# A change to a kernel

A Trainium2 kernel in raw Bass. Each change is traced through the code before it is run; then its result is given, and at the end why.

## The inputs

The reference program's inputs, by name, type and shape:

~~~text
L0_attn_a_x: float32 [4, 512, 256]
L0_attn_a_log_decay: float32 [16]
L0_attn_a_Wq: float32 [256, 256]
L0_attn_a_Wk: float32 [256, 256]
L0_attn_a_Wv: float32 [256, 256]
L0_attn_a_Wo: float32 [256, 256]
L0_attn_a_Wg1: float32 [256, 16]
L0_attn_a_Wg2: float32 [16, 256]
L0_attn_a_norm_w: float32 [256]
L0_attn_b_Wq: float32 [256, 256]
L0_attn_b_Wk: float32 [256, 64]
L0_attn_b_Wv: float32 [256, 64]
L0_attn_b_Wout: float32 [256, 256]
L0_ffn_gate_weight: float32 [32, 256]
L0_ffn_gate_up_proj: float32 [32, 192, 256]
L0_ffn_down_proj: float32 [32, 256, 96]
~~~

## The kernel

This version passes the check below. Parts that the changes do not touch are left out, as marked.

~~~python
from contextlib import ExitStack, contextmanager
import concourse.bass as bass
import numpy as np
from concourse import mybir
F32 = mybir.dt.float32
F32R = mybir.dt.float32r
I32 = mybir.dt.int32
U32 = mybir.dt.uint32
ALU = mybir.AluOpType
ACT = mybir.ActivationFunctionType
AX = mybir.AxisListType
P = 128
B, N, D = 4, 512, 256
TT = N // P
NT = B * TT
KD = D // P
H, HD = 16, 16
KV = 4
# ... lines 19 to 24 left out
QKV = D + 2 * KV * HD
# ... lines 26 to 65 left out
def loaded_parts(nc, ctx, name, shape):
    hi = ctx.enter_context(nc.sbuf_tensor(f"{name}_hi", shape, F32R))
    area = Area(nc, ctx, f"{name}_area", int(np.prod(shape[1:])))
    return Parts(hi, Placer(area, name).take("lo", shape, F32R)), Placer(area, name).take("raw", shape, F32)
# ... lines 70 to 75 left out
    def settle(self):
        self.eng.wait_ge(self.sem, self.base + self.n)
# ... lines 78 to 89 left out
def lightning(nc, X, ident, ps, d, routing, xs_dram, tables_loaded, first_loads, x_loaded):
# ... lines 91 to 99 left out
    with ExitStack() as ctx:
        signal = ctx.enter_context(signals(nc))
        def sb(n, shape, dt=F32):
            return ctx.enter_context(nc.sbuf_tensor(f"a_{n}", shape, dt))
# ... lines 104 to 211 left out
        def split_loaded(eng, loads, loaded):
            eng.wait_ge(loaded, 16 * len(loads))
            for w, raw, _ in loads:
                nc.scalar.copy(w.hi[:, :, :], raw[:, :, :]).then_inc(w_hi_done, 1)
        def split_rest(eng, loads, before):
            for i, (w, raw, _) in enumerate(loads):
                eng.wait_ge(w_hi_done, before + i + 1)
                nc.vector.tensor_tensor(w.lo[:, :, :], raw[:, :, :], w.hi[:, :, :].bitcast(F32),
                                        ALU.subtract).then_inc(w_lo_done, 1)
        @block.sync
        def _(sp):
            first_loads(sp, 0)
            sp.dma_start(ident[:, :], d["ident"]).then_inc(ident_loaded, 16)
            for _, raw, src in early:
                sp.dma_start(raw[:, :, :], src.rearrange("p (k n) -> p k n", k=KD)).then_inc(early_loaded, 16)
            for dst, src in consts:
                sp.dma_start(dst[:, :], src).then_inc(const_loaded, 16)
            for _, raw, src in late:
                sp.dma_start(raw[:, :, :], src.rearrange("p (k n) -> p k n", k=KD)).then_inc(late_loaded, 16)
# ... lines 231 to 377 left out
        def _(act):
# ... lines 379 to 443 left out
            for s in range(STEPS_AHEAD):
                project(s, 0, 0)
                if s == 1:
                    act.wait_ge(const_loaded, 16 * len(consts))
                    for h in range(H):
                        ins = nc.scalar.activation(decay[:, h, :], gap[:, :], ACT.Exp, scale=ld_heads[:, h:h + 1])
                    ins.then_inc(decay_raw, 1)
                    for m in range(KD):
                        nc.scalar.activation(q_decay[:, m, :], ahead[:, :], ACT.Exp, scale=ld_rows[:, m:m + 1])
                    act.wait_ge(k_left_done, 1)
                    nc.scalar.activation(k_decay[:, :], k_left[:, :], ACT.Exp)
                    nc.scalar.activation(chunk_decay[:, :], ld_rows[:, :], ACT.Exp,
# ... lines 456 to 463 left out
        def _(pool):
            def mask(u, b):
# ... lines 466 to 474 left out
                nc.gpsimd.tensor_tensor(q_mask[:, q % 2, :, :], src, rows, ALU.mult).then_inc(mask_ready, 1)
            def finish(n, q, b):
# ... lines 477 to 484 left out
                if q == 2 and exists(c - 1):
# ... lines 486 to 488 left out
                    nc.gpsimd.tensor_tensor(sq[:, :], og[:, (n - 1) % 2, :], og[:, (n - 1) % 2, :],
                                            ALU.mult).then_inc(sq_ready, 1)
# ... lines 491 to 518 left out
        def _(dve):
# ... lines 520 to 530 left out
            def decayed(n, b):
# ... lines 532 to 536 left out
                nc.vector.tensor_tensor(k_dec[:, n % 2, :].rearrange("p (h e) -> p h e", e=HD),
                                        k_tok[:, n, :].rearrange("p (h e) -> p h e", e=HD),
                                        k_decay[:, :, None].broadcast_to([P, H, HD]),
                                        ALU.mult).then_inc(dec_ready, 1)
                nc.vector.tensor_tensor(q_dec[:, n % 2, :, :], q_t[:, :, n * P:(n + 1) * P], q_decay[:, :, :],
                                        ALU.mult).then_inc(dec_ready, 1)
            def weigh(u, b):
                q = u % QUADS
                dve.wait_ge(score_ready, UNITS * b + u + 1)
                nc.vector.tensor_tensor(weights[:, q % 2, :, :],
                                        ps[:, bank_s + q % 2, :].rearrange("p (j c) -> p j c", j=4),
                                        decay[:, 4 * q:4 * q + 4, :], ALU.mult).then_inc(weight_ready, 1)
            def own_blocks(n, b):
# ... lines 550 to 556 left out
                ins = nc.vector.tensor_tensor(dst, ps[:, bank_kv, :].rearrange("p (m c) -> p m c", m=KD),
                                              diagonal[:, None, :].broadcast_to([P, KD, HH * PAD]), ALU.mult)
                ins.then_inc(outer_masked, 1)
            def next_state(n, b):
# ... lines 561 to 564 left out
                for m in range(KD):
                    ins = nc.vector.scalar_tensor_tensor(out=state[:, (n + 1) % 2, m, :], in0=state[:, n % 2, m, :],
                                                         scalar=chunk_decay[:, m:m + 1], in1=outer[:, m, :],
                                                         op0=ALU.mult, op1=ALU.add)
                ins.then_inc(state_ready, 1)
            def finish(n, q, b):
# ... lines 571 to 575 left out
                if q == 2 and exists(c - 3):
                    dve.wait_ge(y_ready, c - 2)
                    x = X[:, bass.ds(c - 3, 1), :]
                    nc.vector.tensor_tensor(x, x, ps[:, bank_y, D:2 * D][:, None, :], ALU.add).then_inc(y_added, 1)
                if q == 1 and exists(c - 1):
# ... lines 581 to 585 left out
                    nc.vector.tensor_tensor(og[:, (n - 1) % 2, :].rearrange("p (h e) -> p h e", e=HD), src,
                                            gate[:, (n - 1) % TT, :].rearrange("p (h e) -> p h e", e=HD),
                                            ALU.mult).then_inc(og_ready, 1)
                if q == 2 and exists(c - 2):
                    rows = og[:, n % 2, :].rearrange("p (h e) -> p h e", e=HD)
                    dve.wait_ge(rrms_ready, 2 * (c - 1))
                    nc.vector.tensor_tensor(rows, rows, rrms[:, :, None].broadcast_to([P, H, HD]),
                                            ALU.mult).then_inc(scaled, 1)
# ... lines 594 to 596 left out
                    nc.vector.tensor_tensor(og_norm[:, :], og[:, n % 2, :], norm_w[:, :], ALU.mult).then_inc(normed, 1)
                if q == 3 and exists(c - 1):
                    dve.wait_ge(sq_ready, c)
                    nc.vector.tensor_reduce(ss[:, :], sq[:, :].rearrange("p (h e) -> p h e", e=HD),
                                            AX.X, ALU.add).then_inc(ss_ready, 1)
# ... lines 602 to 604 left out
                    nc.vector.tensor_scalar(ms[:, :], ss[:, :], 1.0 / HD, 1e-5, ALU.mult, ALU.add).then_inc(ms_ready, 1)
# ... lines 606 to 641 left out
            nc.vector.tensor_scalar(k_left[:, :], ld_heads[:, :], left[:, 0:1], None,
                                    ALU.mult).then_inc(k_left_done, 1)
            dve.wait_ge(decay_raw, 2)
            nc.vector.tensor_tensor(decay[:, :, :], decay[:, :, :], causal[:, None, :].broadcast_to([P, H, P]),
                                    ALU.mult).then_inc(decay_done, 1)
# ... lines 647 to 652 left out
class Norm:
    def __init__(self, nc, take, signal, name, xn, tiles=TT):
        def sb(n, shape):
            return take(f"{name}_{n}", shape, F32)
# ... lines 657 to 659 left out
        self.steps = 2 * tiles + 1
# ... lines 661 to 673 left out
    def statistics(self, eng, steps, f, x):
# ... lines 675 to 682 left out
        nc.vector.tensor_tensor(self.var_eps[:, :], self.mean_var[:, :, 1], self.eps[:, :],
                                ALU.add).then_inc(self.var_ready, 1)
# ... lines 685 to 688 left out
    def scale(self, eng, f, x):
# ... lines 690 to 692 left out
        for t in range(self.tiles):
            self.nc.vector.tensor_scalar(self.xn[:, t, :], x[:, t, :], self.mean_var[:, t, 0:1],
                                         self.rstd[:, t:t + 1], ALU.subtract, ALU.mult).then_inc(self.xn_ready, 1)
# ... lines 696 to 723 left out
        self.slot = sb("slot", [P, TT])
class Routing:
# ... lines 726 to 730 left out
        def sb(n, shape, dt=F32):
            return take(f"{name}_{n}", shape, dt)
# ... lines 733 to 764 left out
        self.before = sb("before", [P, TT + 1, E])
# ... lines 766 to 822 left out
        nc, ps = self.nc, banks
# ... lines 824 to 851 left out
    def scalar(self, act, step, f, banks):
# ... lines 853 to 857 left out
        if step == 7:
            act.wait_ge(self.shifted, f + 1)
            nc.scalar.activation(self.ex[:, :, :], self.shift[:, :, :], ACT.Exp).then_inc(self.exp_done, 1)
    def vector(self, dve, step, f, banks):
        nc, tables = self.nc, self.tables
        steps = Steps(dve, self.vec)
        steps.n = self.vec_n
        def each(v, n):
            return v[:, :, None].broadcast_to([P, TT, n])
        if step == 0:
# ... lines 868 to 873 left out
            nc.vector.tensor_scalar(self.var_eps[:, :], self.mean_var[:, :, 1], 1e-5, None,
                                    ALU.add).then_inc(self.var_ready, 1)
        if step == 2:
# ... lines 877 to 880 left out
            for t in range(TT):
                nc.vector.tensor_scalar(rows[:, t, 0:D], self.X[:, f * TT + t, :], self.mean_var[:, t, 0:1],
                                        self.rstd[:, t:t + 1], ALU.subtract, ALU.mult).then_inc(self.xn_ready, 1)
# ... lines 884 to 890 left out
        if step == 7:
            dve.wait_ge(self.const_set, self.CONSTANTS)
            dve.wait_ge(self.exp_done, f + 1)
            steps(nc.vector.tensor_reduce(self.den[:, :], self.ex[:, :, :], AX.X, ALU.add))
# ... lines 895 to 897 left out
            steps(nc.vector.tensor_tensor(self.prob[:, :, 0:E], self.ex[:, :, :], each(self.rden, E), ALU.mult))
# ... lines 899 to 902 left out
        if step == 8:
# ... lines 904 to 915 left out
            for t in range(TT):
                steps(nc.vector.tensor_tensor(self.before[:, t + 1, :], self.before[:, t, :], self.chosen[:, t, :],
                                              ALU.add))
# ... lines 919 to 921 left out
            nc.vector.tensor_reduce(self.total[:, :], self.best[:, :, :], AX.X,
                                    ALU.add).then_inc(self.chosen_ready, 1)
        if step == 9:
# ... lines 925 to 929 left out
            steps(nc.vector.tensor_tensor(self.renorm[:, :, :], self.best[:, :, :], each(self.rtotal, TOPK),
                                          ALU.mult))
            steps.settle()
            steps(nc.vector.tensor_tensor_scan(self.nth.rearrange("p t e -> p (t e)"),
                                               self.ones8[:, 0:TT * E],
                                               self.chosen[:, :, :].rearrange("p t e -> p (t e)"), 0.0, ALU.mult,
                                               ALU.add))
            for t in range(TT):
                steps(nc.vector.tensor_tensor_scan(self.cum[:, t, :], self.ones8[:, 0:TOPK], self.renorm[:, t, :],
                                                   0.0, ALU.mult, ALU.add))
# ... lines 940 to 943 left out
        if step == 10:
            steps(nc.vector.scalar_tensor_tensor(out=self.x_rows(f)[:, :, D + E:ROW], in0=self.nth,
                                                 scalar=float(f * TT * P * RANKS), in1=each(tables.slot, E),
                                                 op0=ALU.add, op1=ALU.add))
            steps(nc.vector.tensor_tensor(self.kept[:, :, :], self.best[:, :, 0:RANKS], self.active[:, :, :], ALU.mult))
            steps(nc.vector.tensor_scalar(self.inactive[:, :, :], self.active[:, :, :], -1.0, None, ALU.add))
            steps.settle()
            steps(nc.vector.tensor_reduce(self.mass[:, :], self.kept[:, :, :], AX.X, ALU.add))
            steps(nc.vector.tensor_tensor(self.key[:, :, 0:RANKS], self.kept[:, :, :], self.inactive[:, :, :], ALU.add))
# ... lines 953 to 961 left out
            steps(nc.vector.tensor_tensor(self.x_rows(f)[:, :, D:D + E], self.found[:, :, :], each(self.rmass, E),
                                          ALU.mult))
        if step == 12:
            dve.wait_ge(self.pos_ready, f + 1)
            steps.settle()
            steps(nc.vector.tensor_tensor(self.place[:, :, :], banks[3][:, 0:TT * E].rearrange("p (t e) -> p t e", e=E),
                                          self.chosen[:, :, :], ALU.mult))
# ... lines 969 to 975 left out
            nc.vector.tensor_scalar(self.index[:, f, :, :], self.placed8[:, :, 0:RANKS], -1.0, None,
                                    ALU.add).then_inc(self.index_ready, 1)
# ... lines 978 to 980 left out
        for n, (after, tiles) in enumerate(PHASES):
            if after == f and step in (13, 14):
                self.list_tiles(dve, step, n, tiles)
    def tiles_of(self, steps, dst, count, more):
        nc = self.nc
        steps(nc.vector.tensor_scalar(self.counts[:, 0, :], count, float(more), None, ALU.add))
# ... lines 987 to 994 left out
        steps = Steps(dve, self.lst)
        steps.n = self.lst_n
# ... lines 997 to 1007 left out
    def list_tiles(self, dve, step, n, tiles):
        nc, tables = self.nc, self.tables
        steps = Steps(dve, self.lst)
        steps.n = self.lst_n
# ... lines 1012 to 1017 left out
        if step == 13:
# ... lines 1019 to 1035 left out
            steps(nc.vector.tensor_tensor_scan(flat(self.upto), self.ones8[:, 0:Q * E], flat(self.avail), 0.0, ALU.mult,
                                               ALU.add))
# ... lines 1038 to 1040 left out
        if step == 14:
# ... lines 1042 to 1051 left out
            steps(nc.vector.scalar_tensor_tensor(out=self.ahead[:, 0:Q, :], in0=self.ahead[:, 0:Q, :], scalar=float(P),
                                                 in1=each(tables.first), op0=ALU.mult, op1=ALU.add))
            steps.settle()
            steps(nc.vector.tensor_tensor(both(self.le), both(self.own),
                                          tables.expert[:, None, 0:Q * E].broadcast_to([P, 2, Q * E]), ALU.mult))
            steps(nc.vector.tensor_reduce(self.valid[:, :], both(self.own), AX.X, ALU.add))
            steps.settle()
            steps(nc.vector.tensor_reduce(self.eid[:, :], both(self.le), AX.X, ALU.add))
            steps(nc.vector.tensor_tensor(both(self.own), both(self.own), twice(self.ahead), ALU.mult))
            steps.settle()
            steps(nc.vector.tensor_reduce(self.row[:, :], both(self.own), AX.X, ALU.add))
            steps(nc.vector.tensor_tensor(self.valid[:, :], self.valid[:, :], tables.shift[:, :], ALU.mult))
            steps.settle()
            steps(nc.vector.tensor_tensor(self.row[:, :], self.row[:, :], self.valid[:, :], ALU.add))
            if final:
                steps(nc.vector.tensor_scalar(self.pads[:, :], self.count[:, 0, :], -1.0, None, ALU.add))
            else:
                steps(nc.vector.tensor_scalar(flat(self.used), flat(self.since), -1.0, float(tiles), ALU.mult, ALU.add))
# ... lines 1070 to 1072 left out
                for q in range(Q):
                    steps(nc.vector.scalar_tensor_tensor(out=self.done_tiles[:, :], in0=self.used[:, q, :], scalar=0.0,
                                                         in1=self.done_tiles[:, :], op0=ALU.max, op1=ALU.add))
# ... lines 1076 to 1078 left out
            nc.vector.tensor_tensor(self.tab[:, n, 2:4], self.row[:, :], tables.dummy[:, :], ALU.add).then_inc(self.listed, 1)
# ... lines 1080 to 1082 left out
class Results:
# ... lines 1084 to 1109 left out
    def add(self, dve, t):
        dve.wait_ge(self.loaded[t % self.RING], 16 * (t // self.RING + 1))
        parts, left = self.parts[:, t % self.RING, :, :], RANKS
        for fold in range(self.FOLDS):
            pairs, left = left // 2, (left + 1) // 2
            self.nc.vector.tensor_tensor(parts[:, 0:pairs, :], parts[:, 0:pairs, :], parts[:, left:left + pairs, :],
                                         ALU.add).then_inc(self.folded, 1)
            dve.wait_ge(self.folded, self.FOLDS * t + fold + 1)
        self.nc.vector.tensor_tensor(self.X[:, t, :], self.X[:, t, :], parts[:, 0, :], ALU.add).then_inc(self.added, 1)
def experts(nc, ident, ps, name, routing, w_gu, w_d, xs_dram, results, steps_at, scatters_at, results_at, loads_at,
# ... lines 1120 to 1128 left out
    with ExitStack() as ctx:
        signal = ctx.enter_context(signals(nc))
        def sb(n, shape, dt=F32):
            return ctx.enter_context(nc.sbuf_tensor(f"{name}_{n}", shape, dt))
# ... lines 1133 to 1294 left out
        def _(dve):
            def gated(u):
                experts = experts_of(dve, mybir.EngineType.DVE, u)
                dve.wait_ge(loaded[u % RING], 32 * (u // RING + 1))
                results.wait_free(dve, u)
                i = results.at(u)
                for j in range(2):
                    nc.vector.tensor_copy(results.slots[:, i, j:j + 1], xs[:, u % RING, j, bass.ds(experts[j] + D + E, 1)])
                dve.wait_ge(silu_done, u + 1)
                if u >= 2:
                    dve.wait_ge(h_turned, u - 1)
                else:
                    dve.wait_ge(h_zero, 1)
                for j in range(2):
                    share = xs[:, u % RING, j, bass.ds(experts[j] + D, 1)]
                    up = ps[:, bank_gu[u % 2], j * GU + INTER:(j + 1) * GU]
                    ins = nc.vector.scalar_tensor_tensor(out=h[:, u % 2, j, 0:INTER], in0=up, scalar=share,
                                                         in1=gate[:, u % 2, j, :], op0=ALU.mult, op1=ALU.mult)
                ins.then_inc(h_ready, 1)
            nc.vector.memset(h[:, :, :, INTER:], 0.0).then_inc(h_zero, 1)
            for u in range(PAIRS + 6 * TT):
                if 0 <= u - 1 < PAIRS:
                    gated(u - 1)
                for step, f in steps_at(u):
                    routing.vector(dve, step, f, bank_route)
                for t in adds_at(u):
                    results.add(dve, t)
        @block.gpsimd
        def _(pool):
            for u in range(PAIRS + FLUSH):
                for step, f in steps_at(u):
                    routing.gpsimd(pool, step, f)
                for f, k in scatters_at(u):
                    routing.scatter(pool, f, k, xs_dram)
                for v in results_at(u):
                    pool.wait_ge(y_ready, v + 1)
                    results.scatter(pool, v)
            if out_rows is None:
                results.wait_scattered(pool, PAIRS - LATER)
def attention(nc, X, ident, ps, d, area, turned_area, routing, xs_dram, results, load_down):
    PAIRS = H // 2
    SRC = 4 * HD
    GROUP = TT * 2
    UNITS = KV * GROUP
    ROT = D + KV * HD
    HEADS = H + KV
    STEPS = UNITS // 2
    RING = 4
    LATE = 5
    TURNS = 26
    AFTER = (1, 3, 4)
    with ExitStack() as ctx:
        signal = ctx.enter_context(signals(nc))
        def sb(n, shape, dt=F32):
            return ctx.enter_context(nc.sbuf_tensor(f"b_{n}", shape, dt))
        def sem(n):
            return signal(f"b_{n}")
        w_qkv, w_qkv_raw = loaded_parts(nc, ctx, "b_w_qkv", [P, KD * QKV])
        wqkv = Parts(*(w.rearrange("p (k n) -> p k n", k=KD) for w in (w_qkv.hi[:, :], w_qkv.lo[:, :])))
        w_out, w_out_raw = loaded_parts(nc, ctx, "b_w_out", [P, KD, D])
        cos = sb("cos", [P, TT, HD])
        sin = sb("sin", [P, TT, HD])
        ahead = Placer(area, "b")
        xt = Parts(sb("xt_hi", [P, KD, N], F32R), sb("xt_lo", [P, KD, N], F32R))
        work = ahead.take("work", [P, TT * H * SRC], F32)
        raw = ahead.take("raw", [P, TT, QKV], F32)
        k_stack = ahead.take("k_stack", [P, TT * KV, 2 * SRC], F32)
        v_pad = sb("v_pad", [P, TT, KV, PAD])
        ssq = sb("ssq", [P, 2, TT])
# ... lines 1364 to 1369 stand in the diff
        k_t = sb("k_t", [P, KV, N], F32R)
        assert nc.sbuf_base <= RESULTS_AT + (RESULTS - LATER) * 2 * D * 4
        probs = sb("probs", [P, RING, 2, N])
        enc = sb("enc", [P, N])
        rsum = sb("rsum", [P, TT, G])
        heads = sb("heads", [P, TT, D])
        in_turn = Placer(turned_area, "b_turned")
        heads_t = Parts(in_turn.take("hi", [P, KD, 2 * P], F32R), in_turn.take("lo", [P, KD, 2 * P], F32R))
        assert nc.sbuf_base <= PARTS_AT
        term1 = work[:, 0:TT * ROT].rearrange("p (t n) -> p t n", t=TT)
        term2 = work[:, TT * ROT:2 * TT * ROT].rearrange("p (t n) -> p t n", t=TT)
        squares = work[:, 2 * TT * ROT:3 * TT * ROT].rearrange("p (t n) -> p t n", t=TT)
        q_stack = work[:, :].rearrange("p (r c) -> p r c", c=SRC)
        vec, const_loaded, zeroed, root_set = sem("vec"), sem("const_loaded"), sem("zeroed"), sem("root_set")
        qkv_ready, qkv_sb, squares_done = sem("qkv_ready"), sem("qkv_sb"), sem("squares_done")
        mean_ready, rrms_ready, rotated = sem("mean_ready"), sem("rrms_ready"), sem("rotated")
        q_hi, k_hi, q_stacked, k_stacked = sem("q_hi"), sem("k_hi"), sem("q_stacked"), sem("k_stacked")
        q_turned, k_turned, q_parts, k_parts = sem("q_turned"), sem("k_turned"), sem("q_parts"), sem("k_parts")
        v_copied = sem("v_copied")
        logits_ready, exp_done, values_done = sem("logits_ready"), sem("exp_done"), sem("values_done")
        enc_sb, enc_turned, rsum_ready, head_ready = (sem("enc_sb"), sem("enc_turned"), sem("rsum_ready"),
                                                      sem("head_ready"))
        heads_turned, heads_hi, heads_lo = sem("heads_turned"), sem("heads_hi"), sem("heads_lo")
        y_ready, y_added = sem("y_ready"), sem("y_added")
        w_loaded, w_hi_done, w_lo_done = sem("w_loaded"), sem("w_hi_done"), sem("w_lo_done")
        VEC = norm.steps + 6 * TT
        FINISH = 10
        bank_values, bank_out = 6, 7
        banks_route = [ps[:, 4, :], ps[:, 5, :], ps[:, 4, :], ps[:, 7, :]]
        ROUTE = {10: 0, 11: 1, 12: 2, 16: 4, 17: 5, 18: 6, 20: 7, 22: 8, 24: 9, 26: 10, 29: 11, 30: 12, 31: 13}
        ROUTE_LAST = {10: 0, 11: 1, 12: 2, 13: 4, 14: 5, 15: 6, 16: 7, 17: 8, 18: 9, 19: 10, 21: 11, 22: 12, 23: 13, 24: 14}
        LATE_PAIRS = range(TILES // 2 - LATER, TILES // 2)
        block = ctx.enter_context(nc.Block())
        consts = [(w_out_raw[:, :, :].rearrange("p k n -> p (k n)"), d["Wout"]),
                  (cos[:, :, :].rearrange("p t n -> p (t n)"), d["cos"]),
                  (sin[:, :, :].rearrange("p t n -> p (t n)"), d["sin"])]
        raw_q = raw[:, :, 0:D]
        raw_k = raw[:, :, D:ROT]
        q_rows = q_stack.rearrange("p (t h) c -> p t h c", t=TT)
        k_rows = k_stack[:, :, :].rearrange("p (t g) (r s e) -> p t g r s e", t=TT, r=4, s=2)
        def by_head(v):
            return v.rearrange("p t (h e) -> p t h e", e=HD)
        def first(b):
            return isinstance(b, int) and b == 0
        def last(b):
            return isinstance(b, int) and b == B - 1
        def x_of(f):
            return X[:, bass.ds(f * TT, TT), :]
        def turn_bank(f, i):
            return 0 if first(f) and i < LATE and i % 2 == 1 else 4
        def heads_bank(y, b):
            return ps[:, y if last(b) else bank_out, :]
        def project_bank(y, b):
            return ps[:, 2 + y if last(b) else bank_out, :]
        def steps_at(slot, b):
            table = ROUTE_LAST if last(b) else ROUTE
            if b >= 1 and slot in table:
                yield table[slot], b - 1
                if slot == UNITS - 1:
                    yield table[slot] + 1, b - 1
        def slots_of(spans, slot):
            at = 0
            for begin, end, each in spans:
                if begin <= slot < end:
                    return range(at + (slot - begin) * each, at + (slot - begin + 1) * each)
                at += (end - begin) * each
            return range(0)
        def scatters_at(slot, b):
            if b == B - 2:
                for k in slots_of(((2, 10, 1), (17, 27, 2)), slot):
                    yield 0, k
            if last(b):
                for k in slots_of(((0, 10, 1), (12, 21, 2)), slot):
                    yield 1, k
                for k in slots_of(((23, UNITS, 2),), slot):
# ... lines 1445 to 1454 stand in the diff
            for b in range(B):
                body(b, b < B - 1)
        @block.sync
        def _(sp):
            sp.dma_start(w_qkv_raw[:, :], d["WqkvB"]).then_inc(w_loaded, 16)
            for dst, src in consts:
                sp.dma_start(dst, src).then_inc(const_loaded, 16)
            for t in range(TT, NT):
                if t == 3 * TT:
                    results.wait_scattered(sp, TILES // 2)
                results.load(sp, t)
            sp.wait_ge(q_turned, PAIRS * B)
            sp.wait_ge(k_turned, KV * B)
            sp.wait_ge(v_copied, KV * B)
            load_down(sp)
        @block.tensor
        def _(pe):
            def prepare(slot, f):
                if slot == 6:
                    if not first(f):
                        pe.wait_ge(q_parts, PAIRS * f)
                        pe.wait_ge(k_parts, KV * f)
                    for k in range(KD):
                        norm.turn(pe, f, k, ident, ps[:, 4 + k, :])
                if 9 <= slot < 9 + TT:
                    t = slot - 9
                    if t == 0:
                        norm.wait_low(pe, f, KD - 1)
                        pe.wait_ge(w_lo_done, 1)
                    if t >= 2:
                        pe.wait_ge(qkv_sb, TT * f + t - 1)
                    product(nc, ps[:, 4 + t % 2, 0:QKV], [xt[:, k, t * P:(t + 1) * P] for k in range(KD)],
                            [wqkv[:, k, :] for k in range(KD)], True, True).then_inc(qkv_ready, 1)
                if TURNS <= slot < TURNS + LATE:
                    turn(f, slot - TURNS)
            def turn(f, i):
                if i == 0:
                    if f >= 2:
                        pe.wait_ge(routing.shifted, f - 1)
                    pe.wait_ge(qkv_sb, TT * (f + 1))
                    pe.wait_ge(q_stacked, f + 1)
                    pe.wait_ge(k_stacked, f + 1)
                elif turn_bank(f, i) == turn_bank(f, i - 1):
                    pe.wait_ge(q_parts, PAIRS * f + i)
                    pe.wait_ge(k_parts, KV * f + (i + 1) // 2)
                elif i >= 2:
                    pe.wait_ge(q_parts, i - 1)
                    pe.wait_ge(k_parts, i // 2)
                for t in range(TT):
                    rows = q_stack[:, t * H + 2 * i:t * H + 2 * i + 2, :].rearrange("p r c -> p (r c)")
                    ins = nc.tensor.transpose(ps[:, turn_bank(f, i), t * P:(t + 1) * P], rows, ident[:, :])
                ins.then_inc(q_turned, 1)
                if i % 2 == 0:
                    for t in range(TT):
                        ins = nc.tensor.transpose(ps[:, turn_bank(f, i) + 1, t * P:(t + 1) * P],
                                                  k_stack[:, t * KV + i // 2, :], ident[:, :])
                    ins.then_inc(k_turned, 1)
            def logits(u, b):
                g, st, jp = u // GROUP, u // 2 % TT, u % 2
                if u % GROUP == 0:
                    pe.wait_ge(q_parts, PAIRS * b + 2 * g + 2)
                    pe.wait_ge(k_parts, KV * b + g + 1)
                if u < 2 and first(b):
                    pe.wait_ge(q_parts, LATE)
                    pe.wait_ge(k_parts, (LATE + 1) // 2)
                if u >= 2 or not first(b):
                    pe.wait_ge(exp_done, UNITS * b + u - 1)
                for j in range(2):
# ... lines 1523 to 1551 left out
                if y == 0:
                    pe.wait_ge(head_ready, KV * (b + 1))
                if last(b):
                    pe.wait_ge(exp_done, UNITS * B)
                elif y == 1:
                    pe.wait_ge(y_added, 2 * b + 1)
                for k in range(KD):
                    for t in range(2):
                        ins = nc.tensor.transpose(heads_bank(y, b)[:, (2 * k + t) * P:(2 * k + t + 1) * P],
                                                  heads[:, 2 * y + t, k * P:(k + 1) * P], ident[:, :])
                ins.then_inc(heads_turned, 1)
            def project(y, b):
                pe.wait_ge(heads_lo, 2 * b + y + 1)
                if first(b) and y == 0:
                    pe.wait_ge(w_lo_done, 2)
                for t in range(2):
                    ins = product(nc, project_bank(y, b)[:, t * D:(t + 1) * D],
                                  [heads_t[:, k, t * P:(t + 1) * P] for k in range(KD)],
                                  [w_out[:, k, :] for k in range(KD)], True, True)
                ins.then_inc(y_ready, 1)
            def finish(slot, b):
                if slot == 3:
                    turn_values(KV - 1, b)
                if slot == 4:
                    turn_heads(0, b)
                if slot == (5 if last(b) else 7):
                    turn_heads(1, b)
                if slot == 6:
                    project(0, b)
                if slot == 9:
                    project(1, b)
            def body(b, more):
                for u in range(UNITS):
                    logits(u, b)
                    if u >= RING - 1 and u % 2 == 1:
                        values(u // 2 - 1, b)
                    elif u == 1 and not first(b):
                        values(STEPS - 1, b - 1)
                    if u % GROUP == 3 and u > GROUP:
                        turn_values(u // GROUP - 1, b)
                    if u in AFTER:
                        turn(b, LATE + AFTER.index(u))
                    if not first(b):
                        finish(u, b - 1)
                    if more:
                        prepare(u, b + 1)
                    for step, f in steps_at(u, b):
                        if step == 4:
                            pe.wait_ge(qkv_sb, TT * min(b + 2, B))
                            pe.wait_ge(q_parts, PAIRS * (b + 1))
                            pe.wait_ge(k_parts, KV * (b + 1))
                        if step == 11:
                            pe.wait_ge(head_ready, KV * b + u // GROUP)
                        routing.tensor(pe, step, f, banks_route)
            for slot in range(UNITS):
                prepare(slot, 0)
            batches(body)
            values(STEPS - 1, B - 1)
            for slot in range(FINISH):
                finish(slot, B - 1)
        @block.scalar
        def _(act):
            def prepare(slot, f):
                if slot == 7:
                    for k in range(KD):
                        norm.high(act, f, k, xt, ps[:, 4 + k, :])
                if 10 <= slot < 10 + TT:
                    t = slot - 10
# ... lines 1620 to 1625 stand in the diff
                    nc.scalar.copy(q_rows[:, :, :, 0:HD].bitcast(F32R), by_head(raw_q)).then_inc(q_hi, 1)
                if slot == 22:
                    nc.scalar.copy(q_rows[:, :, :, HD:2 * HD].bitcast(F32R), by_head(raw_q)).then_inc(q_hi, 1)
                if slot == 23:
                    for r in range(4):
                        nc.scalar.copy(k_rows[:, :, :, r, 0, :].bitcast(F32R), by_head(raw_k)).then_inc(k_hi, 1)
                if TURNS < slot <= TURNS + LATE:
                    q_out(f, slot - TURNS - 1)
            def q_out(f, i):
                act.wait_ge(q_turned, PAIRS * f + i + 1)
                nc.scalar.copy(q_t[:, i, :], ps[:, turn_bank(f, i), :]).then_inc(q_parts, 1)
            def finish(slot, b):
                if slot in (5, 8):
                    y = 0 if slot == 5 else 1
                    act.wait_ge(heads_turned, 2 * b + y + 1)
                    if y == 1:
                        act.wait_ge(y_ready, 2 * b + 1)
                    nc.scalar.copy(heads_t.hi[:, :, :],
                                   heads_bank(y, b).rearrange("p (k n) -> p k n", k=KD)).then_inc(heads_hi, 1)
            def body(b, more):
                for u in range(UNITS):
                    if not first(b):
                        finish(u, b - 1)
                    if u - 1 in AFTER:
                        q_out(b, LATE + AFTER.index(u - 1))
                    if more:
                        prepare(u, b + 1)
                    act.wait_ge(logits_ready, UNITS * b + u + 1)
                    if u == 0 and first(b):
                        results.wait_scattered(act, TILES // 2)
                    if u >= RING or not first(b):
                        act.wait_ge(values_done, STEPS * b + u // 2 - 1)
                    nc.scalar.activation(probs[:, u % RING, :, :], ps[:, 2 * (u % 2):2 * (u % 2) + 2, :], ACT.Exp,
                                         scale=float(HD) ** -0.5).then_inc(exp_done, 1)
                    for step, f in steps_at(u, b):
                        routing.scalar(act, step, f, banks_route)
            act.wait_ge(w_loaded, 16)
            nc.scalar.copy(w_qkv.hi[:, :], w_qkv_raw[:, :]).then_inc(w_hi_done, 1)
            act.wait_ge(const_loaded, 16 * len(consts))
# ... lines 1665 to 1670 stand in the diff
        @block.gpsimd
        def _(pool):
# ... lines 1673 to 1683 stand in the diff
                                            ALU.pow).then_inc(rrms_ready, 1)
            def body(b, more):
                for u in range(UNITS):
                    if more:
                        prepare(u, b + 1)
                    for step, f in steps_at(u, b):
                        routing.gpsimd(pool, step, f)
                    for v in results_at(u, b):
                        results.scatter(pool, v)
                    for f, k in scatters_at(u, b):
                        routing.scatter(pool, f, k, xs_dram)
            norm.exponent(pool)
            routing.exponent(pool)
            nc.gpsimd.memset(root[:, :, :], -0.5).then_inc(root_set, 1)
            norm.invert(pool, 0)
            nc.gpsimd.memset(v_pad[:, :, :, :], 0.0).then_inc(zeroed, 1)
            pool.wait_ge(zeroed, 1)
            nc.gpsimd.memset(v_pad[:, :, :, HD:HD + 1], 1.0).then_inc(zeroed, 1)
            pool.wait_ge(root_set, 1)
            for slot in range(UNITS):
                prepare(slot, 0)
                for v in results_at(slot, -1):
                    results.scatter(pool, v)
            batches(body)
        @block.vector
        def _(dve):
            half = HD // 2
            def rotate(t, f, steps):
                def table(v, o, n):
                    return v[:, t, None, o:o + n].broadcast_to([P, HEADS, n])
                rows, cos_term, sin_term = (v[:, t, 0:ROT].rearrange("p (h e) -> p h e", e=HD)
                                            for v in (raw, term1, term2))
                if first(f) and t == 0:
                    dve.wait_ge(const_loaded, 16 * len(consts))
                dve.wait_ge(qkv_sb, TT * f + t + 1)
                if t > 0 or not first(f):
                    steps.settle()
                steps(nc.vector.tensor_tensor(cos_term, rows, table(cos, 0, HD), ALU.mult))
                steps(nc.vector.tensor_tensor(sin_term[:, :, 0:half], rows[:, :, half:HD], table(sin, 0, half),
                                              ALU.mult))
                steps(nc.vector.tensor_tensor(sin_term[:, :, half:HD], rows[:, :, 0:half], table(sin, half, half),
                                              ALU.mult))
                steps.settle()
            def prepare(slot, f, done):
                steps = Steps(dve, vec, f * VEC)
                steps.n = done
                if slot == 0:
                    dve.wait_ge(results.added, TT * (f + 1))
                    norm.statistics(dve, steps, f, x_of(f))
                if slot == 5:
                    if not first(f):
                        dve.wait_ge(q_turned, PAIRS * f)
                    norm.scale(dve, f, x_of(f))
                if slot == 8:
# ... lines 1738 to 1755 stand in the diff
                    nc.vector.tensor_tensor(raw_k, raw_k, rrms[:, 1, :, None].broadcast_to([P, TT, KV * HD]),
                                            ALU.mult).then_inc(rotated, 1)
                if slot == 23:
                    dve.wait_ge(q_hi, 2 * f + 1)
                    dve.wait_ge(rotated, f + 1)
                    for c in (2, 3):
                        ins = nc.vector.tensor_tensor(q_rows[:, :, :, c * HD:(c + 1) * HD], by_head(raw_q),
                                                      q_rows[:, :, :, 0:HD], ALU.subtract)
                    ins.then_inc(q_stacked, 1)
                if slot == 24:
                    dve.wait_ge(q_hi, 2 * (f + 1))
                    dve.wait_ge(k_hi, 4 * (f + 1))
                    for r in range(4):
                        ins = nc.vector.tensor_tensor(k_rows[:, :, :, r, 1, :], by_head(raw_k), k_rows[:, :, :, 0, 0, :],
                                                      ALU.subtract)
                    ins.then_inc(k_stacked, 1)
                    assert steps.n == VEC, steps.n
                if TURNS < slot <= TURNS + LATE:
                    k_out(f, slot - TURNS - 1)
                if slot in (25, 26, 27):
                    copy_v(slot - 25)
                return steps.n
            def copy_v(g):
                o = ROT + g * HD
                nc.vector.tensor_copy(v_pad[:, :, g, 0:HD], raw[:, :, o:o + HD]).then_inc(v_copied, 1)
            def k_out(f, i):
                if i % 2 == 0:
                    dve.wait_ge(k_turned, KV * f + i // 2 + 1)
                    nc.vector.tensor_copy(k_t[:, i // 2, :], ps[:, turn_bank(f, i) + 1, :]).then_inc(k_parts, 1)
            def encode(g, b):
                dve.wait_ge(values_done, STEPS * b + TT * (g + 1))
                if g >= 1 or not first(b):
                    dve.wait_ge(enc_turned, KV * b + g)
                nc.vector.tensor_copy(enc[:, :], ps[:, bank_values, :]).then_inc(enc_sb, 1)
            def normalise(g, b):
                dve.wait_ge(enc_turned, KV * b + g + 1)
                if g == 0 and not first(b):
                    dve.wait_ge(heads_turned, 2 * b)
                values = ps[:, bank_out, :].rearrange("p (t j e) -> p t j e", t=TT, j=G)
                nc.vector.reciprocal(rsum[:, :, :], values[:, :, :, HD]).then_inc(rsum_ready, 1)
                dve.wait_ge(rsum_ready, KV * b + g + 1)
                nc.vector.tensor_tensor(by_head(heads[:, :, :])[:, :, g * G:(g + 1) * G, :], values[:, :, :, 0:HD],
                                        rsum[:, :, :, None].broadcast_to([P, TT, G, HD]),
                                        ALU.mult).then_inc(head_ready, 1)
            def add_out(y, b):
                dve.wait_ge(y_ready, 2 * b + y + 1)
                x = X[:, bass.ds(b * TT + 2 * y, 2), :]
                nc.vector.tensor_tensor(x, x, project_bank(y, b).rearrange("p (t n) -> p t n", t=2),
                                        ALU.add).then_inc(y_added, 1)
            def finish(slot, b):
                if slot == 1:
                    encode(KV - 1, b)
                if slot == 3:
                    normalise(KV - 1, b)
                if slot in (5, 8):
                    y = 0 if slot == 5 else 1
                    dve.wait_ge(heads_hi, 2 * b + y + 1)
                    nc.vector.tensor_tensor(heads_t.lo[:, :, :],
                                            heads_bank(y, b).rearrange("p (k n) -> p k n", k=KD),
                                            heads_t.hi[:, :, :].bitcast(F32), ALU.subtract).then_inc(heads_lo, 1)
                if slot == 6:
                    add_out(0, b)
                if slot == 9:
                    add_out(1, b)
            def body(b, more):
                done = 0
                for u in range(UNITS):
                    if u % GROUP == 1 and u > GROUP:
# ... lines 1824 to 1838 left out
                    for t in adds_at(u, b):
                        results.add(dve, t)
            done = 0
            routing.set_constants()
            for slot in range(UNITS):
                for t in adds_at(slot, -1):
                    results.add(dve, t)
# ... lines 1846 to 1863 left out
        def sb(n, shape, dt=F32):
            return ctx.enter_context(nc.sbuf_tensor(n, shape, dt))
        X = sb("X", [P, NT, D])
        ident = sb("ident", [P, P])
        ps = ctx.enter_context(nc.psum_tensor("ps", [P, 8, N], F32))
# ... lines 1869 to 1967 left out
def constants():
# ... lines 1969 to 1993 left out
    sin, cos = np.sin(angle), np.cos(angle)
    for name, v in (("sin", np.concatenate([-sin, sin], 1)), ("cos", np.concatenate([cos, cos], 1))):
# ... lines 1996 to 2026 left out
~~~

## The check

Each version is built for the chip and then run in the instruction-level simulator with its race detector on. The run must end, and the outputs must be finite and agree with the reference within bounds. A version can fail by a data race, a semaphore race, a deadlock, NaN or inf, wrong values, a read of memory that it has not written, or a refusal by the build. The simulator fills memory that was never written with NaN and refuses most reads of bytes that still belong to an earlier tile. The race detector takes semaphore waits and drains, with what follows from them, as order. Queue order serves between TensorE's matmuls and transposes, except in the row-tile case below; on another engine it does not order a compute instruction's write after an earlier compute instruction's read, whatever the distance. It also counts as data races, when nothing orders them, two engines on one PSUM bank and 32-partition quadrant, reads included; two matmuls from different row tiles of one tiling mode into one bank and quadrant; and two Pool instructions in which different Q7 cores both read or both write the same 16 partitions, the cores being counted from each operand's start partition. A wait on an engine's compute instruction covers its earlier compute instructions. Most reads of SBUF or PSUM bytes last written under another tensor's name are refused, padding included.

## Change 1, to the kernel above

~~~diff
--- before.py
+++ after.py
@@ -1364,6 +1364,7 @@
         mean_sq = sb("mean_sq", [P, 2, TT])
         rrms = sb("rrms", [P, 2, TT])
         root = sb("root", [P, 2, TT])
+        warm = sb("warm", [P, 1])
         xn = work[:, 0:TT * D].rearrange("p (t n) -> p t n", t=TT)
         norm = Norm(nc, sb, signal, "ln", xn)
         q_t = sb("q_t", [P, PAIRS, N], F32R)
@@ -1445,10 +1446,10 @@
                     yield 2, k
         def results_at(slot, b):
             if b < 0:
-                for i in slots_of(((2, 5, 1), (17, 21, 2)), slot):
+                for i in slots_of(((0, 7, 1), (17, 19, 2)), slot):
                     yield LATE_PAIRS[i]
         def adds_at(slot, b):
-            sums = {-1: {6: 4, 10: 5, 26: 6, 30: 7}, 0: {1: 8, 3: 9, 13: 10, 28: 11}, 1: {13: 12, 23: 13, 27: 14, 31: 15}}
+            sums = {-1: {9: 4, 16: 5, 26: 6, 30: 7}, 0: {1: 8, 3: 9, 13: 10, 28: 11}, 1: {13: 12, 23: 13, 27: 14, 31: 15}}
             if b in sums and slot in sums[b]:
                 yield sums[b][slot]
         def batches(body):
@@ -1620,6 +1621,7 @@
                     if t == 0 and not first(f):
                         act.wait_ge(v_copied, KV * f)
                     act.wait_ge(qkv_ready, TT * f + t + 1)
+                    nc.scalar.activation(squares[:, t, :], ps[:, 4 + t % 2, 0:ROT], ACT.Square).then_inc(squares_done, 1)
                     nc.scalar.copy(raw[:, t, :], ps[:, 4 + t % 2, 0:QKV]).then_inc(qkv_sb, 1)
                 if slot == 21:
                     act.wait_ge(rotated, f + 1)
@@ -1665,6 +1667,7 @@
             for slot in range(UNITS):
                 prepare(slot, 0)
             nc.scalar.copy(w_out.hi[:, :, :], w_out_raw[:, :, :]).then_inc(w_hi_done, 1)
+            nc.scalar.activation(warm[:, :], cos[:, 0, 0:1], ACT.Exp)
             batches(body)
             for slot in range(FINISH):
                 finish(slot, B - 1)
@@ -1673,11 +1676,6 @@
             def prepare(slot, f):
                 if slot == 1 and not first(f):
                     norm.invert(pool, f)
-                if 11 <= slot < 11 + TT:
-                    t = slot - 11
-                    pool.wait_ge(qkv_sb, TT * f + t + 1)
-                    nc.gpsimd.tensor_tensor(squares[:, t, :], raw[:, t, 0:ROT], raw[:, t, 0:ROT],
-                                            ALU.mult).then_inc(squares_done, 1)
                 if slot == 16:
                     pool.wait_ge(mean_ready, f + 1)
                     nc.gpsimd.tensor_tensor(rrms[:, :, :], mean_sq[:, :, :], root[:, :, :],
@@ -1738,18 +1736,22 @@
                     for k in range(KD):
                         norm.low(dve, f, k, xt, ps[:, 4 + k, :])
                 if 11 <= slot < 11 + TT:
-                    rotate(slot - 11, f, steps)
-                if 12 <= slot < 12 + TT:
-                    t = slot - 12
+                    t = slot - 11
                     dve.wait_ge(squares_done, TT * f + t + 1)
                     steps(nc.vector.tensor_reduce(ssq[:, 0, t:t + 1], squares[:, t, 0:D], AX.X, ALU.add))
                     steps(nc.vector.tensor_reduce(ssq[:, 1, t:t + 1], squares[:, t, D:ROT], AX.X, ALU.add))
-                    steps(nc.vector.tensor_tensor(raw[:, t, 0:ROT], term1[:, t, :], term2[:, t, :], ALU.add))
-                if slot == 15:
+                if slot == 10 + TT:
                     steps.settle()
                     nc.vector.tensor_scalar(mean_sq[:, 0, :], ssq[:, 0, :], 1.0 / D, 1e-6, ALU.mult, ALU.add)
                     nc.vector.tensor_scalar(mean_sq[:, 1, :], ssq[:, 1, :], 1.0 / (KV * HD), 1e-6, ALU.mult,
                                             ALU.add).then_inc(mean_ready, 1)
+                if 11 <= slot < 11 + TT:
+                    rotate(slot - 11, f, steps)
+                if 12 <= slot < 12 + TT:
+                    t = slot - 12
+                    steps(nc.vector.tensor_tensor(raw[:, t, 0:ROT], term1[:, t, :], term2[:, t, :], ALU.add))
+                if slot == 11 + TT:
+                    steps.settle()
                 if slot == 17:
                     dve.wait_ge(rrms_ready, f + 1)
                     nc.vector.tensor_tensor(raw_q, raw_q, rrms[:, 0, :, None].broadcast_to([P, TT, D]), ALU.mult)
~~~

### Trace

1. The diff by hunk.
 - New SBUF tensor `warm` [P, 1], allocated ahead of `norm`, `q_t` and `k_t`.
 - `results_at` spans become (0,7,1),(17,19,2). `adds_at` for batch -1 moves t=4 from slot 6 to 9 and t=5 from 10 to 16.
 - ScalarE gains a `Square` from PSUM bank `4 + t % 2` into `squares[:, t, :]`, incrementing `squares_done`.
 - ScalarE gains an unsignalled `Exp` into `warm` from `cos`.
 - Pool loses its `squares` multiply with its `qkv_sb` wait.
 - VectorE reduces before `rotate`; the mean moves from slot 15 to 14; a settle stays at slot 15.

2. `warm` and space. One fp32 per partition is added before `assert nc.sbuf_base <= RESULTS_AT + ...` and before `assert nc.sbuf_base <= PARTS_AT`. Growth is 4 bytes, or a small padded unit. Values of `RESULTS_AT`, `PARTS_AT` and the allocations below are left out, so the slack cannot be formed. If either assertion fails the build stops; nothing printed shows that. Later tensors are 4-byte types, so a 4-byte shift keeps element alignment.

3. Is `results_at` still complete? Old count: 3 + 4*2 = 11. New count: 7 + 2*2 = 11. Slot 0 yields index 0, slot 6 index 6, slot 17 indices 7 and 8, slot 18 indices 9 and 10. The order is unchanged and nothing repeats. ScalarE's `results.wait_scattered(act, TILES // 2)` stands in body b=0, after all of them.

4. Can the moved adds stall? t=4,5,6,7 are still summed in order before batch 0, and `prepare(0, 1)` waits `results.added >= 8`, which they supply. Pool at slot 16 waits `mean_ready` = 1, issued by VectorE in slot 14, ahead of add t=5 in slot 16. Pool's early scatters follow `norm.invert(pool, 0)`, fed by VectorE slot 0, ahead of every moved add. `results.load` and `scatter` bodies are left out, but SP's printed wait on all scatters comes only at t=12. No cycle appears.

5. Is `Square` legal, and is its PSUM access ordered? ScalarE may read PSUM; the output is fp32 SBUF, 320 elements per partition. It follows `act.wait_ge(qkv_ready, TT * f + t + 1)`. The bank is rewritten by product t+2, which waits `qkv_sb >= TT*f + t + 1` as evaluated at t+2; that count belongs to the copy issued right after this Square, and a wait on it covers the earlier Square. For t=2, 3 the turns later wait `qkv_sb >= TT * (f + 1)`. Neighbouring t uses the other of banks 4 and 5, so PE writing t=1 does not meet ScalarE on t=0. The bank window is the one the copy already had.

6. Do the `squares` bytes collide with older uses? `work` holds 4*16*64 = 4096 elements. ROT = 320, so `term1` is 0..1279, `term2` 1280..2559, `squares` 2560..3839; `xn` is 0..1023. Of the views of `work`, only `q_stack`, covering everything, overlaps. For f >= 1, do the transposes of batch f-1 finish before ScalarE writes? ScalarE's `q_out` for i=7 runs in body slot 5 and waits `q_turned >= 8*(f-1) + 8`; Square runs from slot 10. PE's transposes themselves waited on `q_stacked`, so VectorE's writes are covered too. Closed by `act.wait_ge(q_turned, PAIRS * f + i + 1)`.

7. The other direction: ScalarE's `q_rows` copy at slot 21 overwrites `squares`. It waits `rotated >= f + 1`, incremented by VectorE after the reduces and, through them, after `squares_done`. Ordered.

8. VectorE reads `squares` after `squares_done >= 4f + t + 1`; at f=0 that is 1..4, at f=3 13..16. ScalarE is now the only incrementer, four per batch. Same supply.

9. Step counts by hand. Slot 11: two reduces, rotate's three. Slot 12: two reduces t=1, rotate t=1, add t=0. Slot 15: add t=3. Per tile 2 + 3 + 1 = 6, so `VEC = norm.steps + 6 * TT` and its assertion hold.

10. Is the mean read of `ssq` ordered? The Trainium skill's VectorE page warns that the drain does not make a same-engine read-after-write safe. Slot 14 does reduces t=3 and then `steps.settle()`, which covers all eight reduces, before `mean_sq`. Rewriting `ssq` in batch f+1: VectorE waited `rrms_ready >= f + 1` in slot 17, which follows Pool's wait on `mean_ready`, hence the `ssq` reads. Rewriting `mean_sq` is closed by that same wait.

11. Is `raw` safe? Add t writes `raw[:, t]` that rotate t read; rotate ends with `steps.settle()`. The removed `squares_done` wait guarded Pool's read of `raw`, which no longer exists. Add t=3 in slot 15 is settled by the new `if slot == 11 + TT` line, so the slot 17 multiply reads finished data. `term1` and `term2` of tile t were settled before the add. Overwriting `raw` next batch keeps `v_copied >= KV * f`.

12. Did removing Pool's work drop an order someone leaned on? `v_pad` memsets on Pool precede `copy_v` on VectorE, which waits `zeroed >= 2` in slot 23. Formerly `squares_done` carried that order too. VectorE also still waits `rrms_ready` in slot 17, from a Pool instruction after both memsets, and the first `copy_v` is in slot 25. So that closes. Rewriting `rrms` follows `mean_ready`, issued after VectorE's earlier batch reads it waited past.

13. Progress: ScalarE issues Square t in slot 10+t, VectorE waits in slot 11+t, where it already waited on `qkv_sb` of the same tile. No new circular wait, and `mean_ready` is only earlier.

14. `warm`: `cos` is a loaded tensor and ScalarE earlier waits `const_loaded` for all constants; VectorE only reads `cos`. `warm` is written once, never read, finite since |cos| <= 1. Its missing semaphore harms nothing. The Trainium skill's ScalarE page says a table switch costs time, and that the compiler normally places the load, so alternating Square and Exp is at most a matter of speed. Square of the fp32 PSUM values equals the old product of their fp32 copies within rounding.

15. Weighing: no certain fault was found. The riskiest new access is ScalarE's write into `squares` over `q_stack`, closed by its own `q_turned` wait; the `v_pad` order is next, closed by `zeroed` and `rrms_ready`. The residue is the unseen slack of the two space assertions and unseen `Results` code. A pass is forecast.

Verdict before the run: it passes the check (chance of passing: 86 in 100).

### Result

The version passed the check. It also gave the right result on a Trainium2 chip.

## Why change 1 passed

A near version failed with a data race:

~~~text
RaceCondition: Single-core race (core 0)
WRITE(b_warm) without proper synchronization with prior op READ(ys_52) that updates f_result_scattered15 to 80, but this WRITE only waited on f_result_scattered15 >= 64. The prior op is SDMA packets on SWDGE queue 0 (qPoolDynamic) engines 0,1,2,3,4,5,6,7,8,9,10,11,12,13,14,15 (#242 on engine 0).
[cut]
~~~

From that version to this one:

~~~diff
--- before.py
+++ after.py
@@ -1365,4 +1365,5 @@
         rrms = sb("rrms", [P, 2, TT])
         root = sb("root", [P, 2, TT])
+        warm = sb("warm", [P, 1])
         xn = work[:, 0:TT * D].rearrange("p (t n) -> p t n", t=TT)
         norm = Norm(nc, sb, signal, "ln", xn)
@@ -1372,5 +1373,4 @@
         probs = sb("probs", [P, RING, 2, N])
         enc = sb("enc", [P, N])
-        warm = sb("warm", [P, 1])
         rsum = sb("rsum", [P, TT, G])
         heads = sb("heads", [P, TT, D])
~~~

The riskiest place is the new `warm`, written by `nc.scalar.activation(warm[:, :], cos[:, 0, 0:1], ACT.Exp)` just before `batches(body)`. ScalarE only reaches `results.wait_scattered(act, TILES // 2)` inside `body`, at u == 0 of batch 0. At the `Exp`, Pool's last result scatters may therefore still be reading their source slots.

What keeps it right is the place of `warm = sb("warm", [P, 1])`: above `assert nc.sbuf_base <= RESULTS_AT + (RESULTS - LATER) * 2 * D * 4`. The names suggest that everything allocated above that line lies below the last LATER result slots. The slots below are likely finished through `results.wait_scattered(pool, PAIRS - LATER)`. The allocator and the addresses are left out.

In the near version the same line stood after `enc`, below the assertion, where bytes may coincide with late slots. The message shows such an overlap, though it does not name the slot as a late one: WRITE(b_warm) met a prior READ(ys_52) by SWDGE packets that raises `f_result_scattered15` to 80, while the write had waited only for 64. Nothing else differs between the versions. `probs` and `enc` lie beyond the assertion too, but ScalarE writes `probs` only after its wait for all scatters. The deciding rule, from the check and the message, is that a write must be ordered after a DMA's read of the same bytes.

The trace in hindsight. Step 11 calls the `squares_done` wait removed, while the diff keeps it and moves it one slot earlier, ahead of the reduces; what went is Pool's read of `raw`. The pass was reached without the real risk. Step 2 quoted the deciding assertion but used it only for space and alignment, not as the border of the late result slots. Step 14's "Its missing semaphore harms nothing" looked for readers of `warm` and did not ask who still read those bytes under an older name; it holds here only through the placement. Step 3 named `results.wait_scattered(act, TILES // 2)` but did not note that the `Exp` precedes it. Step 15 ranked `squares` over `q_stack` riskiest, which the near run does not bear out. The recounts hold: 11 scatters, 6 steps per tile, 4096 elements of `work`. Steps 2 and 4 left `RESULTS_AT` and the `Results` code open; the result settles that both assertions hold and that the run ends.

To carry over. When a scratch tensor is added whose write comes before a wait for DMA scatters, check on which side of the address assertions it is allocated and which DMA may still be reading those bytes.
